# A change to a kernel

A Trainium2 kernel in Tile. Each change is traced through the code before it is run; then its result is given, and at the end why.

## The inputs

From the reference program:

~~~python
kernel_name = 'mk_sandwich_d2_jaxref_r4_96a8b0'
~~~

The reference program's inputs, by name, type and shape:

~~~text
L0_attn_x: float32 [2, 2048, 256]
L0_attn_w_attn: float32 [768, 256]
L0_attn_w_proj: float32 [256, 256]
L0_ffn_gate_w: float32 [8, 256]
L0_ffn_w1: float32 [8, 256, 704]
L0_ffn_w2: float32 [8, 704, 256]
L0_ffn_w3: float32 [8, 256, 704]
L0_ffn_sw1: float32 [256, 384]
L0_ffn_sw2: float32 [384, 256]
L0_ffn_sw3: float32 [256, 384]
L1_attn_Wq: float32 [256, 256]
L1_attn_Wk: float32 [256, 256]
L1_attn_Wv: float32 [256, 256]
L1_attn_Wo: float32 [256, 256]
L1_attn_G1: float32 [256, 16]
L1_attn_G2: float32 [16, 256]
L1_attn_gamma: float32 [256]
L1_attn_beta: float32 [256]
L1_attn_theta: float32 [16, 1, 16]
L1_ffn_wf: float32 [256, 256]
L1_ffn_uf: float32 [256, 256]
L1_ffn_bf: float32 [256]
L1_ffn_wi: float32 [256, 256]
L1_ffn_ui: float32 [256, 256]
L1_ffn_bi: float32 [256]
L1_ffn_wc: float32 [256, 256]
L1_ffn_uc: float32 [256, 256]
L1_ffn_bc: float32 [256]
L1_ffn_wo: float32 [256, 256]
L1_ffn_uo: float32 [256, 256]
L1_ffn_bo: float32 [256]
L1_ffn_in_c: float32 [256]
~~~

## The kernel

This version passes the check below. Parts that the changes do not touch are left out, as marked.

~~~python
import math
from contextlib import ExitStack
import concourse.bass as bass
import concourse.tile as tile
from concourse import mybir
from concourse._compat import with_exitstack
from concourse.masks import make_identity
F32 = mybir.dt.float32
I32 = mybir.dt.int32
AF = mybir.ActivationFunctionType
ALU = mybir.AluOpType
AX = mybir.AxisListType
PSUM = bass.MemoryType.PSUM
P = 128
D = 256
NT = 32
NU = 16
NBLK = 8
E = 8
HID = 704
SHID = 384
BS = 256
SS = 128
NL, NM = 32, 8
NX = 4
# ... lines 26 to 34 stand in the diff
    ("d5", 6), ("ao_ap", 4), ("k2", 5), ("G1", 5), ("Y1", 5), ("cq", 2), ("pt2", 3), ("cp0", 3),
    ("ao_ad", 4), ("rn_st", 4), ("d7", 6), ("an_ap", 1), ("sc", 2), ("k3", 5), ("cp1", 3),
    ("rn_pw", 4), ("mx0", 2), ("xt", 1), ("cp2", 3), ("pt3", 3), ("xc", 1), ("d3", 6),
    ("rn_nr", 4), ("cp3", 3), ("rn_ap", 4), ("sb0", 2), ("ex0", 2), ("mx1", 2), ("v", 2),
    ("sb1", 2), ("py", 3), ("X2", 5), ("mx2", 2), ("d6", 6), ("cy", 3), ("k4", 5), ("rx", 4),
    ("kp", 5), ("d2", 6), ("po", 3), ("an_pw", 0), ("G2", 5), ("mx3", 2), ("sb2", 2), ("sm0", 2),
    ("d4", 6), ("Y2", 5), ("k5", 5), ("ex1", 2), ("rc", 4), ("sm1", 2), ("ex2", 2), ("pn0", 2),
    ("sb3", 2), ("X0", 4), ("cv", 2), ("ex3", 2), ("d0", 5), ("pl", 4), ("pn1", 2), ("ao_st", 3),
# ... lines 43 to 48 stand in the diff
    ("cq1", 2), ("pn0", 3), ("ps", 2), ("tk0", 2), ("ck1", 2), ("cn_pw", 1), ("cn_nr", 1),
    ("os0", 3), ("cn_ap", 1), ("g1", 0), ("po", 3), ("co_pw", 4), ("g2", 0), ("ck0", 2),
    ("xt", 1), ("dl", 2), ("sd", 2), ("co_nr", 4), ("xc", 1), ("gt", 3), ("pe1", 2), ("tq0", 2),
    ("g0", 0), ("co_ap", 4), ("qk0", 1), ("ci_st", 3), ("et13", 2), ("cq0", 2), ("qk1", 1),
    ("ci_pw", 3), ("et12", 2), ("et10", 2), ("et11", 2), ("s1", 0), ("sq0", 1), ("s0", 0),
    ("vz0", 1), ("ci_nr", 3), ("sq1", 1), ("z0", 1), ("pe0", 2), ("co_ad", 4), ("v0", 1),
    ("rk0", 1), ("rk1", 1), ("ci_ap", 3), ("bo_st", 0), ("bo_pw", 0), ("ga", 3), ("rq1", 1),
    ("bo_nr", 0), ("vz1", 1), ("bo_ap", 0), ("rq0", 1), ("pn1", 2), ("et00", 2),
# ... lines 57 to 62 left out
def interleave(gens):
    gens = list(gens)
    while gens:
        left = []
        for g in gens:
            try:
                next(g)
                left.append(g)
            except StopIteration:
                pass
        gens = left
def skewed(items, stages, fillers={}):
    for tick in range(len(items) + len(stages) - 1):
        gens = []
        for s in range(len(stages) - 1, -1, -1):
            if 0 <= tick - s < len(items):
                gens.append(stages[s](items[tick - s]))
        if tick in fillers:
            gens.append(fillers[tick])
        interleave(gens)
def flow(items, order, pieces):
    last = max(lag for _, lag in order)
    for tick in range(len(items) + last):
        for name, lag in order:
            if 0 <= tick - lag < len(items):
                yield name, tick - lag
                pieces[name](items[tick - lag])
def pieces_of(pieces):
    def put(*index):
        def named(fn):
            if not index:
                pieces[fn.__name__] = fn
            for i in index:
                pieces[f"{fn.__name__}{i}"] = lambda it, i=i: fn(it, i)
# ... lines 97 to 107 left out
):
    nc = tc.nc
    const = ctx.enter_context(tc.tile_pool(name="const", bufs=1))
    xpool = ctx.enter_context(tc.tile_pool(name="xres", bufs=1))
    wpool = ctx.enter_context(tc.tile_pool(name="wts", bufs=2))
    small = ctx.enter_context(tc.tile_pool(name="small", bufs=8))
    xs = []
    for u in range(NU):
        xu = xpool.tile([P, 2, D], F32, name=f"x{u}")
        xs.append(xu)
# ... lines 118 to 134 left out
    def ln_stats(srcs, nm, eps=EPS, act=False):
        n = len(srcs)
        mv = small.tile([P, n, 2], F32, name=f"mv_{nm}", tag="mv")
        for i, s in enumerate(srcs):
# ... lines 139 to 152 left out
    def ln_apply(dst, src, stats, i):
        mv, rs, nm_rs = stats
        if nm_rs is not None:
# ... lines 156 to 162 left out
    def load_shared(i):
        wa = wpool.tile([P, 2, 2 * HID], F32, name=f"was{i}", tag="wa")
        wb = wpool.tile([P, 6, D], F32, name=f"wbs{i}", tag="wb")
# ... lines 166 to 175 left out
    def load_up(b, ev):
        wa = wpool.tile([P, 2, 2 * HID], F32, name=f"wa{b}", tag="wa")
        w1e = w1[bass.ds(ev, 1)].rearrange("o (k p) f -> p (o k) f", p=P)
        w3e = w3[bass.ds(ev, 1)].rearrange("o (k p) f -> p (o k) f", p=P)
        nc.sync.dma_start(out=wa[:, :, 0:HID], in_=w1e)
        nc.sync.dma_start(out=wa[:, :, HID : HID + 64], in_=w3e[:, :, 640:HID])
        nc.sync.dma_start(out=wa[:, :, HID + 64 : 2 * HID], in_=w3e[:, :, 0:640])
        return wa
    def load_down(b, ev):
        wb = wpool.tile([P, 6, D], F32, name=f"wb{b}", tag="wb")
        w2e = w2[bass.ds(ev, 1)]
        nc.sync.dma_start(
            out=wb[:, 0:5, :],
            in_=w2e[:, 0:640, :].rearrange("o (c p) d -> p (o c) d", p=P),
        )
        for h in range(2):
            nc.sync.dma_start(
                out=wb[64 * h : 64 * h + 64, 5, :],
                in_=w2e[:, 640:HID, :].rearrange("o p d -> p (o d)"),
            )
        return wb
    dram = ctx.enter_context(tc.tile_pool(name="rows", bufs=1, space=bass.MemoryType.DRAM))
    xg_d = dram.tile([NS, D], F32, name="xg_d")
    yg_d = dram.tile([NL * BS + NM * SS, D], F32, name="yg_d")
    ysh_d = dram.tile([NT * P, D], F32, name="ysh_d")
    th_d = dram.tile([4, 4, 16], F32, name="th_d")
    wts = [const.tile([P, NT], F32, name=f"wt{i}") for i in range(2)]
    slots = [const.tile([P, NT], I32, name=f"slot{i}") for i in range(2)]
# ... lines 204 to 207 left out
            on = pool.tile([P, D], F32, name=f"on_{nm}_{t}", tag="on", bufs=2)
            ln_apply(on, po[:, t, :], stats, t)
            nc.gpsimd.tensor_tensor(xs[u][:, t, :], xs[u][:, t, :], on, ALU.add)
    S2 = {u: {} for u in range(NU)}
    pieces = {}
    piece = pieces_of(pieces)
    def norm_pieces(pieces, S2, nm, src, dst, eps=EPS):
# ... lines 215 to 223 left out
        def power(u):
            rs = small.tile([P, 2], F32, name=f"rs_{nm}{u}", tag="rs")
            nc.gpsimd.tensor_tensor(rs, S2[u][nm][1], nhalf[:, :2], ALU.pow)
            S2[u][nm].append(rs)
        def shift(u):
# ... lines 229 to 231 left out
            S2[u][nm].append(nr)
        def apply(u):
            _, _, rs, nr = S2[u].pop(nm)
            to, of = dst(u), src(u)
            for t in range(2):
                nc.scalar.activation(
                    to[:, t, :], of[:, t, :], AF.Identity,
# ... lines 239 to 243 left out
    def fy(u):
        y = kb.tile([P, 2, D], F32, name=f"k_y{u}", tag="k_y", bufs=3)
        nc.sync.dma_start(
            out=y, in_=ysh_d[u * 256 : (u + 1) * 256, :].rearrange("(t p) d -> p t d", p=P)
# ... lines 248 to 250 left out
    def g(u, n):
        t, i = n // 2, n % 2
        rows = kb.tile([P, D], F32, name=f"k_g{u}_{n}", tag="k_g", bufs=6)
        nc.gpsimd.indirect_dma_start(
            out=rows,
            out_offset=None,
            in_=yg_d[:, :],
            in_offset=bass.IndirectOffsetOnAxis(
                ap=yslots[i][:, 2 * u + t : 2 * u + t + 1], axis=0
            ),
        )
        S2[u]["g", n] = rows
# ... lines 263 to 278 left out
    xrow = const.tile([P, NT, D], F32, name="xrow")
    table = [
        xrow[:, 2 * j : 2 * j + 2, :].rearrange("p a b -> p (a b)") for j in range(NT // 2)
    ]
    xt_stack = ExitStack()
    xtp = xt_stack.enter_context(tc.tile_pool(name="xtp", bufs=1))
    xnT = [xtp.tile([P, 2, 512], F32, name=f"xnT{i}") for i in range(NBLK)]
    lg = xtp.tile([P, NT, E], F32, name="lg")
# ... lines 287 to 292 stand in the diff
        wp = ph.enter_context(tc.tile_pool(name="a_w", bufs=1, side="right"))
        ab = ph.enter_context(tc.tile_pool(name="a_sb", bufs=2, side="right"))
        ps_mm = ph.enter_context(tc.tile_pool(name="a_mm", bufs=4, space=PSUM))
        ps_s = ph.enter_context(tc.tile_pool(name="a_s", bufs=4, space=PSUM))
        load_x(0)
# ... lines 298 to 304 left out
        for u in range(1, NU):
# ... lines 306 to 308 left out
        for i in range(3):
            vb = wp.tile([P, 2, 2, 8, 2, 16], F32, name=f"vbd{i}")
            vbds.append(vb)
        nc.vector.memset(vbds[0], 0.0)
        S = {u: {} for u in range(NU)}
        firsts = {}
        first = pieces_of(firsts)
        def rows_of(u):
            return xrow[:, 2 * u : 2 * u + 2, :]
        norm_pieces(firsts, S, "an", lambda u: xs[u], rows_of)
        def turn_unit(src, nm):
            pt = ps_mm.tile([P, 2, 256], F32, name=nm, tag="a_mm")
# ... lines 321 to 333 left out
        def project(u, nm, col0):
            pq = ps_mm.tile([P, 2, 256], F32, name=f"a_p{nm}{u}", tag="a_mm")
# ... lines 336 to 361 left out
        def v(u):
            pv = ps_mm.tile([P, 2, 8, 2, 16], F32, name=f"a_pv{u}", tag="a_mm")
# ... lines 364 to 401 left out
        def mx(u, g):
            m = small.tile([P, 8], F32, name=f"a_mx{u}_{g}", tag="mx")
            nc.vector.tensor_reduce(m, S[u]["s"][g], AX.X, ALU.max)
            S[u]["m", g] = m
        @first(0, 1, 2, 3)
        def sb(u, g):
            pr = ab.tile([P, 8, 64], F32, name=f"a_p{u}_{g}", tag="a_p", bufs=4)
            nc.vector.tensor_tensor(
                pr, S[u]["s"][g], S[u].pop(("m", g)).unsqueeze(2).to_broadcast([P, 8, 64]),
# ... lines 411 to 417 left out
        def sm(u, g):
            tot = small.tile([P, 8], F32, name=f"a_sm{u}_{g}", tag="sm")
            nc.vector.tensor_reduce(tot, S[u]["p", g], AX.X, ALU.add)
# ... lines 421 to 424 left out
        def pn(u, g):
            to = ab.tile([P, 8, 64], F32, name=f"a_pn{u}_{g}", tag="a_pn", bufs=4)
            nc.gpsimd.tensor_tensor(
                to, S[u].pop(("p", g)),
                S[u].pop(("ri", g)).unsqueeze(2).to_broadcast([P, 8, 64]), ALU.mult,
            )
            S[u]["pn", g] = to
        @first(0, 1, 2, 3)
        def pt(u, g):
            to = ps_mm.tile([P, 4, P], F32, name=f"a_pt{u}_{g}", tag="a_mm")
            pn = S[u].pop(("pn", g))
            for c in range(4):
                nc.tensor.transpose(
                    to[:, c, :], pn[:, 2 * c : 2 * c + 2, :].rearrange("p a b -> p (a b)"),
# ... lines 439 to 446 left out
        def py(u):
            to = ps_mm.tile([P, 2, 256], F32, name=f"a_py{u}", tag="a_mm")
# ... lines 449 to 475 left out
        norm_pieces(firsts, S, "ao", lambda u: S[u]["po"], rows_of)
        @first()
        def ao_ad(u):
# ... lines 479 to 482 left out
        norm_pieces(firsts, S, "rn", lambda u: xs[u], rows_of)
# ... lines 484 to 487 left out
        def rx(u):
            S[u]["rx"] = turn_unit(rows_of(u), f"r_xt{u}")
        @first()
        def rc(u):
            nc.scalar.copy(turned(u), S[u].pop("rx"))
        @first()
        def pl(u):
            to = ps_mm.tile([P, 2, E], F32, name=f"r_pl{u}", tag="a_mm")
# ... lines 496 to 499 left out
                        start=(k == 0), stop=(k == 1),
                    )
            S[u]["pl"] = to
        @first()
        def lc(u):
# ... lines 505 to 517 stand in the diff
                    col0 = i * SHID + c * P
                    for k in range(2):
                        nc.tensor.matmul(
                            to[:, i, :], ws_up[:, k, col0 : col0 + P], turned(b)[:, k, :],
                            start=(k == 0), stop=(k == 1),
                        )
            else:
                for t in range(2):
                    for i in range(3):
                        nc.tensor.matmul(
                            to[:, t, :], H[b, i][:, t * P : (t + 1) * P], ws_down[:, i, :],
                            start=(i == 0), stop=(i == 2),
                        )
            H[b, c, "p"] = to
# ... lines 532 to 539 stand in the diff
            else:
                nc.scalar.activation(turned(b), H[b, c, "p"], AF.Copy, scale=0.5)
                nc.sync.dma_start(
                    out=ysh_d[b * 256 : (b + 1) * 256, :].rearrange("(t p) d -> p t d", p=P),
                    in_=turned(b),
                )
# ... lines 546 to 552 stand in the diff
                )
                nc.vector.tensor_tensor(H[b, c], H[b, c], to[:, 1, :], ALU.mult)
# ... lines 555 to 564 stand in the diff
        def later_constants():
            for f in range(4):
                nc.sync.dma_start(
                    out=th_d[f], in_=theta.rearrange("(i s d) f -> f s i d", i=4, s=2)[f, 0]
                )
            for vb in vbds[1:]:
                nc.gpsimd.memset(vb, 0.0)
            nc.gpsimd.memset(zero, 0.0)
            nc.sync.dma_start(
                out=xg_d[E * REG : NS, :].rearrange("(p r) d -> p r d", p=P),
                in_=zero.unsqueeze(1).to_broadcast([P, BS // P, D]),
            )
            for dst, step, base in ((prio, -1, E), (region, REG, 0), (bidx, 1, 0)):
# ... lines 578 to 581 left out
            nc.gpsimd.memset(before, 1.0)
            nc.gpsimd.affine_select(
                out=before, in_=before, compare_op=ALU.is_ge, fill=0.0, base=-1,
                pattern=[[1, P]], channel_multiplier=-1,
            )
# ... lines 587 to 593 stand in the diff
            ts = slice(t0, t0 + n)
            sh = [P, n, E]
            def wide(ap):
                return ap.unsqueeze(2).to_broadcast(sh)
            def col(nm):
                return wp.tile([P, 8], F32, name=f"{nm}{g}", tag=nm)[:, 0:n]
            def full(nm):
                return wp.tile([P, 8, E], F32, name=f"{nm}{g}", tag=nm)[:, 0:n, :]
            def per_tile(ap):
                return ap.unsqueeze(1).to_broadcast(sh)
            lgs = lg[:, ts, :]
            m0 = col("rt_m0")
            nc.vector.tensor_reduce(m0, lgs, AX.X, ALU.max)
            sc = full("rt_sc")
            nc.vector.tensor_tensor(sc, lgs, wide(m0), ALU.subtract)
            yield
            nc.scalar.activation(sc, sc, AF.Exp)
            yield
            s0 = col("rt_s0")
            nc.vector.tensor_reduce(s0, sc, AX.X, ALU.add)
            r0 = col("rt_r0")
            nc.vector.reciprocal(r0, s0)
            nc.vector.tensor_tensor(sc, sc, wide(r0), ALU.mult)
            def best(src, m, eq, nm):
                nc.vector.tensor_reduce(m, src, AX.X, ALU.max)
# ... lines 619 to 621 left out
                nc.vector.tensor_reduce(q, eq, AX.X, ALU.max)
                nc.vector.tensor_tensor(eq, eq, wide(q), ALU.is_equal)
            one, two = (pick[:, ts, :] for pick in picks)
            best(sc, wts[0][:, ts], one, "a")
            yield
            rest = full("rt_rest")
            nc.vector.scalar_tensor_tensor(rest, one, -2.0, sc, ALU.mult, ALU.add)
            best(rest, wts[1][:, ts], two, "b")
            yield
            both = full("rt_both")
            nc.vector.tensor_tensor(both, one, two, ALU.add)
            cum = wp.tile([P, 9, E], F32, name=f"rt_cum{g}", tag="rt_cum", bufs=2)
# ... lines 634 to 638 left out
            yield
            pr = ps_mm.tile([P, n * E], F32, name=f"rt_rank{g}", tag="a_mm")
            nc.tensor.matmul(pr, before, flat2(both), start=True, stop=False)
            nc.tensor.matmul(pr, ones, flat2(cum[:, 0:n, :]), start=False, stop=True)
            yield
            slot = full("rt_slot")
            nc.vector.tensor_tensor(
                slot, pr.rearrange("p (t e) -> p t e", e=E), per_tile(region), ALU.add
            )
            for i, pick in enumerate((one, two)):
                own = full(f"rt_own{i}")
                nc.vector.tensor_tensor(own, pick, slot, ALU.mult)
# ... lines 651 to 699 stand in the diff
                    ends[:, :, e : e + 1], ends[:, :, e - 1 : e], num[:, :, e : e + 1], ALU.add
# ... lines 701 to 717 stand in the diff
                nth, of, float(REG // BS), nth, ALU.mult, ALU.add
            )
            nc.vector.tensor_scalar(
                nth, nth, float(E * REG // BS), float(BS), ALU.min, ALU.mult
            )
# ... lines 723 to 742 stand in the diff
            )
# ... lines 744 to 768 stand in the diff
            nc.vector.scalar_tensor_tensor(
                to_big, to_big, float(BS), region, ALU.mult, ALU.subtract
            )
            nc.vector.tensor_tensor(to_few, few_end, few, ALU.subtract)
            nc.vector.tensor_scalar(to_few, to_few, extra, float(SS), ALU.add, ALU.mult)
            nc.vector.tensor_scalar(to_few, to_few, float(NL * BS), None, ALU.add)
            nc.vector.tensor_tensor(to_few, to_few, start, ALU.subtract)
            nc.vector.tensor_tensor(to_few, to_few, to_big, ALU.subtract)
# ... lines 777 to 784 stand in the diff
                nc.gpsimd.memset(apart, 0.0)
                unit = sends[u][n // 4]
                send(2 * unit + n // 2 % 2, n % 2)
        with tc.manual_schedule(
            engines={
                mybir.EngineType.PE, mybir.EngineType.DVE, mybir.EngineType.Activation,
                mybir.EngineType.Pool,
            }
        ):
            begun = False
            for name, u in flow(list(range(NU)), ORDER_A, firsts):
# ... lines 796 to 810 stand in the diff
        kview = lambda ap, n: ap.rearrange("p (k f) -> p k f", k=n)
        w_qk, w_vz = kview(wl[:, 0:1024], 2), kview(wl[:, 1024:2048], 2)
        for i, src in enumerate((wq, wk)):
            once = src.rearrange("(k p) (h s d) -> k s p h d", p=P, s=2, d=16)
            for k in range(2):
# ... lines 816 to 829 left out
        for i, src in enumerate((gamma, beta, bo)):
            nc.sync.dma_start(
                out=wm[:, 768 + i * D : 1024 + i * D], in_=src.partition_broadcast(P)
            )
        return wl, wm, kview
    kb = ctx.enter_context(tc.tile_pool(name="take", bufs=2, side="right"))
# ... lines 836 to 852 left out
    for i in range(3):
        vz = kb.tile([P, 2, 8, 3, 16], F32, name=f"c_v{i}")
        nc.gpsimd.memset(vz, 0.0)
        vzs.append(vz)
    with ExitStack() as ph:
        yp = ph.enter_context(tc.tile_pool(name="b_y", bufs=1, side="right"))
        hp = ph.enter_context(tc.tile_pool(name="b_h", bufs=2, side="right"))
        ps_up = ph.enter_context(tc.tile_pool(name="b_up", bufs=3, space=PSUM))
# ... lines 861 to 869 stand in the diff
            allow_small_or_imprecise_dtypes=True,
        )
        def angle_piece(i):
            j, s = i // 2, i % 2
            dst = table[j].rearrange("p (h s d) -> p h s d", s=2, d=16)[:, :, s, :]
            ang = hp.tile([P, D], F32, name=f"ang{i}", tag="ang", bufs=1)
            nc.vector.tensor_scalar(ang, th, pos[:, j : j + 1], None, ALU.mult)
# ... lines 877 to 887 left out
            nc.vector.tensor_tensor(
                dst, ang.rearrange("p (h d) -> p h d", d=16),
                kk.rearrange("p (h d) -> p h d", d=16), ALU.add,
            )
            if i % 8 == 7:
# ... lines 893 to 899 stand in the diff
                pg = ps_up.tile([P, 2, BS], F32, name=f"spg{u}_{c}", tag="up")
                for i in range(2):
                    col0 = i * SHID + c * P
                    for k in range(2):
                        nc.tensor.matmul(
                            pg[:, i, :], ws_up[:, k, col0 : col0 + P], xt[:, k, :],
                            start=(k == 0), stop=(k == 1),
                        )
                sg = hp.tile([P, BS], F32, name=f"ssg{u}_{c}", tag="sg", bufs=3)
                nc.scalar.activation(sg, pg[:, 0, :], AF.Silu)
                h = hp.tile([P, BS], F32, name=f"sh{u}_{c}", tag="h", bufs=10)
                nc.vector.tensor_tensor(h, sg, pg[:, 1, :], ALU.mult)
                H[c] = h
                return
            for t in range(2):
                pd = ps_d.tile([P, 2, D], F32, name=f"spd{u}_{t}", tag="pd")[:, 0, :]
                for i in range(3):
                    nc.tensor.matmul(
                        pd, H[i][:, t * P : (t + 1) * P], ws_down[:, i, :],
                        start=(i == 0), stop=(i == 2),
# ... lines 920 to 927 stand in the diff
                got = yp.tile([P, 3, NT], F32, name=f"rt_got{i}")
                for k in range(3):
                    nc.vector.tensor_tensor(
                        own, pick, moves[:, k, :].unsqueeze(1).to_broadcast([P, NT, E]),
                        ALU.mult,
                    )
                    nc.vector.tensor_reduce(got[:, k, :], own, AX.X, ALU.add)
                nc.vector.tensor_tensor(got[:, 2, :], sfs[i], got[:, 2, :], ALU.is_ge)
                nc.vector.tensor_tensor(got[:, 2, :], got[:, 2, :], got[:, 1, :], ALU.mult)
                nc.vector.tensor_tensor(got[:, 0, :], got[:, 0, :], got[:, 2, :], ALU.add)
                nc.vector.tensor_tensor(yslots[i], got[:, 0, :], sfs[i], ALU.add)
        def row_of(b):
            return nc.values_load(
                row0[0:1, b : b + 1], engines=[mybir.EngineType.SP],
# ... lines 942 to 961 stand in the diff
            for k in range(2):
                for t in range(nt):
                    nc.tensor.transpose(
                        pt[:, k, t * P : (t + 1) * P], xg[:, t, k * P : (k + 1) * P], ident
                    )
            xt = hp.tile([P, 2, BS], F32, name=f"xgT{b}", tag="xgT")
            nc.scalar.copy(xt[:, :, 0 : nt * P], pt[:, :, 0 : nt * P])
            return xt
        def up(b, nt, wa, xt):
            n = nt * P
            hs = []
            for c in range(5):
                pg = ps_up.tile([P, 2, BS], F32, name=f"pg{b}_{c}", tag="up")
                for i, col0 in enumerate((c * P, HID + 64 + c * P)):
# ... lines 976 to 980 left out
                sg = hp.tile([P, BS], F32, name=f"sg{b}_{c}", tag="sg", bufs=3)
                nc.scalar.activation(sg[:, 0:n], pg[:, 0, 0:n], AF.Silu)
                h = hp.tile([P, BS], F32, name=f"h{b}_{c}", tag="h", bufs=10)
                nc.vector.tensor_tensor(h[:, 0:n], sg[:, 0:n], pg[:, 1, 0:n], ALU.mult)
                hs.append(h)
            pg = ps_up.tile([P, BS], F32, name=f"pgt{b}", tag="up")
# ... lines 987 to 991 left out
            sg = hp.tile([P, BS], F32, name=f"sgt{b}", tag="sg", bufs=3)
# ... lines 993 to 996 left out
            if nt == 2:
                nc.scalar.activation(sg[64:128, P:BS], pg[0:64, P:BS], AF.Silu)
                nc.vector.tensor_tensor(
                    ht[64:128, :], sg[64:128, P:BS], pg[64:128, P:BS], ALU.mult
                )
            hs.append(ht)
            return hs
        def down(b, nt, wb, hs):
            pds = [
                ps_d.tile([P, 2, D], F32, name=f"pd{b}_{t}", tag="pd")[:, 0, :]
                for t in range(nt)
            ]
            for t in range(nt):
# ... lines 1010 to 1014 left out
            for t in range(nt):
                r = slice(64 * t, 64 * t + 64)
                nc.tensor.matmul(pds[t], hs[5][r, :], wb[r, 5, :], start=False, stop=True)
            yo = hp.tile([P, 2, D], F32, name=f"yo{b}", tag="row", bufs=6)
            for t in range(nt):
                nc.vector.tensor_copy(yo[:, t, :], pds[t])
            r0 = b * BS if b < NL else NL * BS + (b - NL) * SS
            nc.sync.dma_start(
                out=yg_d[r0 : r0 + nt * P, :].rearrange("(t p) d -> p t d", p=P),
                in_=yo[:, 0:nt, :],
            )
        def expert_of(b):
            return nc.values_load(
                owner[0:1, b : b + 1], engines=[mybir.EngineType.SP],
                min_val=0, max_val=E - 1,
                skip_runtime_bounds_check_because="clamped where it is computed",
            )
        line = []
        for i in range(NL):
# ... lines 1034 to 1043 stand in the diff
                ev = expert_of(line[i + 1][0])
                was.append(load_up(i + 1, ev))
# ... lines 1046 to 1051 stand in the diff
                xts.append(x_cols(*line[i + 1], rows[i + 1]))
            if i < 32:
                angle_piece(i)
            if i == 32:
                place_results()
            if pending is not None:
                down(*pending)
            if i + 1 < NB:
                wbs.append(load_down(i + 1, ev))
            pending = (*line[i], wbs[i], hs)
# ... lines 1062 to 1064 left out
        manual.close()
        manual.enter_context(tc.manual_schedule())
        wl, wm, kview = second_weights()
        def until(name, item=0):
            while todo_next[0] != (name, item):
                todo_next[0] = next(todo)
        def gate_product():
            w_g1 = kview(wl[:, 2560:2592], 2)
            pt = ps_t.tile([16, 2, P], F32, name="g1t", tag="xt")
            for k in range(2):
                nc.tensor.transpose(pt[:, k, :], w_g1[:, k, :], ident)
            g1t = wm[0:16, 0:256].rearrange("p (k f) -> p k f", k=2)
            nc.scalar.copy(g1t, pt)
            pg = ps_t.tile([P, 2, D], F32, name="g12", tag="xt")
            for k in range(2):
                nc.tensor.matmul(
                    pg[:, k, :], g1t[:, k, :], wm[0:16, 512:768], start=True, stop=True
# ... lines 1082 to 1101 stand in the diff
    )
    gam, bet, bo_b = wm[:, 768:1024], wm[:, 1024:1280], wm[:, 1280:1536]
    fl = wpool.tile([P, 2 * 2 * HID], F32, name="wl3", tag="wa")
    fm = wpool.tile([P, 6 * D], F32, name="wl4", tag="wb")
    w_x = [kview(fl[:, i * 512 : (i + 1) * 512], 2) for i in range(3)]
    w_c = [kview(fl[:, i * 512 : (i + 1) * 512], 2) for i in (3, 4)]
    w_c.append(kview(fm[:, 0:512], 2))
# ... lines 1109 to 1114 left out
    with ExitStack() as ph:
        cb = ph.enter_context(tc.tile_pool(name="c_sb", bufs=2))
        ps_mm = ph.enter_context(tc.tile_pool(name="c_mm", bufs=2, space=PSUM))
        ps_e = ph.enter_context(tc.tile_pool(name="c_e", bufs=4, space=PSUM))
        ps_n = ph.enter_context(tc.tile_pool(name="c_n", bufs=1, space=PSUM))
        ps_s = ph.enter_context(tc.tile_pool(name="c_s", bufs=1, space=PSUM))
        states = {0: [], 1: []}
        @piece()
        def xt(u):
            pt = ps_mm.tile([P, 2, 256], F32, name=f"c_xt{u}", tag="c_mm")
# ... lines 1125 to 1130 left out
            S2[u].update(pt=pt, kn={}, qT={}, kT={}, et={}, o={})
# ... lines 1132 to 1136 left out
        def project(u, t, nm, w):
            pq = ps_mm.tile([P, 512], F32, name=f"c_p{nm}{u}_{t}", tag="c_mm")
# ... lines 1139 to 1171 left out
        def rotate(eng, dst, src, u, t):
            p = u % 8
            eng.tensor_tensor(
                dst.rearrange("p (h s d) -> p h s d", s=2, d=16),
                src.rearrange("p (h d) -> p h d", d=16).unsqueeze(2).to_broadcast(
# ... lines 1177 to 1190 left out
        def turn(u, t, nm, src):
            pk = ps_mm.tile([P, 4, P], F32, name=f"c_{nm}{u}_{t}", tag="c_mm")
# ... lines 1193 to 1226 left out
        def et(u, ti):
            t, i = int(ti[0]), int(ti[1])
            masked = cb.tile([P, 4, P], F32, name=f"c_et{u}_{t}_{i}", tag="c_et", bufs=8)
            nc.vector.tensor_tensor(
                masked, S2[u]["pe", t][i], causal.unsqueeze(1).to_broadcast([P, 4, P]),
# ... lines 1232 to 1248 left out
        def dl(u):
# ... lines 1250 to 1252 left out
            nc.vector.tensor_tensor(
                st[:, 0:n], pst[:, 0:n],
                diag.rearrange("p f a d -> p f (a d)").unsqueeze(1).to_broadcast(
# ... lines 1256 to 1270 left out
        def pn(u, t):
            out_t = ps_n.tile([P, 2, P], F32, name=f"c_pn{u}_{t}", tag="c_n")
            chunk = 2 * (u % 8) + t
            last = 2 if chunk else 1
            for h in range(2):
                for step in range(last + 1):
                    for c in range(4):
# ... lines 1278 to 1287 left out
                        nc.tensor.matmul(
                            out_t[32 * c : 32 * c + 32, h, :], lhs, rhs,
                            start=(step == 0), stop=(step == last),
                        )
            S2[u]["pn", t] = out_t
        @piece(0, 1)
        def os(u, t):
            o = cb.tile([P, 2, P], F32, name=f"c_os{u}_{t}", tag="c_os", bufs=3)
            nc.scalar.copy(o, S2[u].pop(("pn", t)))
            S2[u]["o"][t] = o
        @piece()
        def po(u):
            out_t = ps_mm.tile([P, 2, D], F32, name=f"c_po{u}", tag="c_mm")
# ... lines 1301 to 1330 left out
        for _ in todo:
            pass
        manual.close()
    with ExitStack() as ph:
        dcs = ph.enter_context(tc.tile_pool(name="d_c", bufs=1))
        db = ph.enter_context(tc.tile_pool(name="d_sb", bufs=2))
        ps_mm = ph.enter_context(tc.tile_pool(name="d_mm", bufs=2, space=PSUM))
        ps_g = ph.enter_context(tc.tile_pool(name="d_g", bufs=3, space=PSUM))
        ps_o = ph.enter_context(tc.tile_pool(name="d_o", bufs=3, space=PSUM))
        vec = dcs.tile([P, 4, 2], F32, name="vec")
        for i, src in enumerate((bf, bi, bc, in_c)):
# ... lines 1342 to 1344 left out
        pb = ps_mm.tile([P, 3, 2], F32, name="d_pb", tag="d_mm")
# ... lines 1346 to 1354 left out
        S = {}
        def d_norm(p):
            S[p] = {"xt": []}
            for b in range(2):
# ... lines 1359 to 1363 left out
                yield
                pt = ps_mm.tile([P, 2, 256], F32, name=f"d_xt{u}", tag="d_mm")
# ... lines 1366 to 1373 left out
                S[p]["xt"].append(xt)
        def gates(p, step):
            xt = S[p]["xt"][step]
            got = []
            for g in range(3):
                pg = ps_g.tile([P, 2, 256], F32, name=f"d_pg{p}_{step}_{g}", tag="d_g")
                for m in range(2):
# ... lines 1381 to 1385 left out
                    for i, (a, r) in enumerate(prods):
# ... lines 1387 to 1393 left out
                got.append(gt)
                yield
            f, i, g = got
# ... lines 1397 to 1408 left out
        def d_first(p):
            yield from gates(p, 0)
        def d_second(p):
            yield from gates(p, 1)
        def d_out(p):
            yield
            yield
# ... lines 1416 to 1425 left out
            nc.vector.tensor_tensor(
                cu, pc, bo_b.unsqueeze(1).to_broadcast([P, 2, D]), ALU.add
            )
            yield
            for b in range(2):
# ... lines 1431 to 1448 left out
                yield
            del S[p]
        skewed(list(range(8)), [d_norm, d_first, d_second, d_out])
def _laid_out(a):
# ... lines 1453 to 1458 left out
    th = np.broadcast_to(a["L1_attn_theta"].reshape(4, 4, 1, 16), (4, 4, 2, 16))
    return {
# ... lines 1461 to 1478 left out
        "theta": c(th.transpose(1, 2, 3, 0).reshape(128, 4)),
# ... lines 1480 to 1493 left out
def kernel(**inputs):
# ... lines 1495 to 1497 left out
    from concourse import mybir as _mybir
    from concourse.bass_utils import run_bass_kernel_spmd as _run
    nc = _bacc.Bacc("TRN2", target_bir_lowering=False, num_devices=1)
    arrays, args = {}, []
    for name, a in _laid_out({k: _np.asarray(v) for k, v in inputs.items()}).items():
        a = _np.ascontiguousarray(a)
        arrays[f"in_{name}_dram"] = a
        args.append(
# ... lines 1506 to 1509 left out
    args.append(
# ... lines 1511 to 1516 left out
~~~

## The check

Each version is built for the chip and then run in the instruction-level simulator with its race detector on. The run must end, and the outputs must be finite and agree with the reference within bounds. A version can fail by a data race, a semaphore race, a deadlock, NaN or inf, wrong values, a read of memory that it has not written, or a refusal by the build. The simulator fills memory that was never written with NaN and refuses most reads of bytes that still belong to an earlier tile. Tile gives a tile its slot at its first write; tiles of one tag take their slots in the order in which the code first writes them, while other ready work may be reordered; a deadlock over slots is found when the kernel is built. The race detector takes semaphore waits and drains, with what follows from them, as order. Queue order serves between TensorE's matmuls and transposes, except in the row-tile case below; on another engine it does not order a compute instruction's write after an earlier compute instruction's read, whatever the distance. It also counts as data races, when nothing orders them, two engines on one PSUM bank and 32-partition quadrant, reads included; two matmuls from different row tiles of one tiling mode into one bank and quadrant; and two Pool instructions in which different Q7 cores both read or both write the same 16 partitions, the cores being counted from each operand's start partition. A wait on an engine's compute instruction covers its earlier compute instructions. Most reads of SBUF or PSUM bytes last written under another tensor's name are refused, padding included.

## Change 1, to the kernel above

~~~diff
--- before.py
+++ after.py
@@ -26,9 +26,10 @@
 NB = NL + NM
 REG = 4352
 NS = E * REG + BS
-GROUPS = (4, 4, 4, 2, 1, 1)
+GROUPS = (4, 4, 2, 2, 2, 1, 1)
+NZ = 14
 NSA = 12
-NSD = 14
+NSD = 13
 EPS = 1e-5
 ORDER_A = (
     ("X1", 5), ("kx", 5), ("pt0", 3), ("an_nr", 1), ("pn3", 3), ("pt1", 3), ("an_st", 0),
@@ -43,6 +44,12 @@
     ("k", 1), ("ao_pw", 3), ("G0", 4), ("sm2", 2), ("Y0", 4), ("ck", 1), ("lc", 4), ("pn2", 2),
     ("ao_nr", 3), ("k1", 4), ("d1", 5), ("sm3", 2), ("q", 1),
 )
+TAIL_A = (
+    "X1.14 ao_ap.15 kx.14 ao_ad.15 G1.14 k2.14 X2.14 d2.13 rn_st.15 rn_pw.15 G2.14 rn_nr.15 "
+    "rn_ap.15 d3.13 d6.13 k3.14 X0.15 rx.15 k4.14 kp.14 rc.15 pl.15 G0.15 k5.14 d7.13 d4.13 "
+    "d5.13 lc.15 k1.15 kx.15 Y2.14 X1.15 d0.14 d1.14 k2.15 G1.15 Y0.15 k3.15 d2.14 d3.14 "
+    "k4.15 kp.15 Y1.15 X2.15 k5.15 d0.15 d1.15 d2.15 d3.15 G2.15"
+).split()
 ORDER_C = (
     ("fy", 0), ("et02", 3), ("bo_ad", 1), ("et01", 3), ("et03", 3), ("tq1", 2), ("be", 4),
     ("z1", 2), ("v1", 2), ("cn_st", 1), ("tk1", 2), ("os1", 3), ("co_st", 4), ("g3", 0),
@@ -287,6 +294,8 @@
     picks = [xtp.tile([P, NT, E], F32, name=f"rt_pick{i}") for i in range(2)]
     sfs = [xtp.tile([P, NT], F32, name=f"rt_sf{i}") for i in range(2)]
     moves = xtp.tile([P, 3, E], F32, name="rt_moves")
+    region = xtp.tile([P, E], F32, name="region")
+    bidx = xtp.tile([P, NL + NX], F32, name="rt_bidx")
     owner = const.tile([P, NB], I32, name="owner")
     row0 = const.tile([P, NB], I32, name="row0")
     with ExitStack() as ph:
@@ -505,13 +514,10 @@
             nc.vector.tensor_copy(lg[:, 2 * u : 2 * u + 2, :], S[u].pop("pl"))
         H = {}
         def part(u, n):
-            b, c = divmod(3 * u + n, 4)
-            return (b, c) if b < NSD else (None, None)
+            return divmod(3 * u + n, 4)
         @first(0, 1, 2)
         def X(u, n):
             b, c = part(u, n)
-            if b is None:
-                return
             to = ps_s.tile([P, 2, 256], F32, name=f"a_sh{b}_{c}", tag="a_s")
             if c < 3:
                 for i in range(2):
@@ -532,8 +538,6 @@
         @first(0, 1, 2)
         def G(u, n):
             b, c = part(u, n)
-            if b is None:
-                return
             if c < 3:
                 H[b, c] = ab.tile([P, 256], F32, name=f"a_h{b}_{c}", tag="a_h", bufs=5)
                 nc.scalar.activation(H[b, c], H[b, c, "p"][:, 0, :], AF.Tanh, scale=0.5)
@@ -546,7 +550,7 @@
         @first(0, 1, 2)
         def Y(u, n):
             b, c = part(u, n)
-            if b is not None and c < 3:
+            if c < 3:
                 to = H.pop((b, c, "p"))
                 nc.vector.scalar_tensor_tensor(
                     H[b, c], H[b, c], 1.0, to[:, 0, :], ALU.add, ALU.mult
@@ -555,10 +559,8 @@
         def pconst(nm, shape):
             return wp.tile(shape, F32, name=nm)
         prio = pconst("prio", [P, E])
-        region = pconst("region", [P, E])
         before = pconst("rt_before", [P, P])
         ones = pconst("rt_ones", [P, P])
-        bidx = pconst("rt_bidx", [P, NL + NX])
         seen = pconst("rt_seen", [P, E])
         zero = wp.tile([P, D], F32, name="zero")
         apart = wp.tile([P, 1], F32, name="apart")
@@ -587,7 +589,7 @@
             nc.gpsimd.memset(ones, 1.0)
             nc.gpsimd.memset(seen, 0.0)
         counted = [seen]
-        dispatched = []
+        dispatched, zeroed = [], []
         def rank(g):
             t0 = 2 * sum(GROUPS[:g])
             n = 2 * GROUPS[g]
@@ -651,49 +653,65 @@
                 nc.vector.tensor_reduce(sfs[i][:, ts], own, AX.X, ALU.add)
                 nc.vector.tensor_copy(slots[i][:, ts], sfs[i][:, ts])
             yield
+        def data_dep(after, name, why):
+            tc.add_manual_dep(
+                after.ins, name,
+                mybir.DependencyInfo(
+                    mybir.DependencyClass.Sync, mybir.DependencyReason.DATA
+                ),
+                reason=why,
+            )
         def sent_to_rows(dma):
             tc.declare_no_dep(
-                dma.ins, group="dispatch", reason="no two tokens share a slot, no block's tail has one"
+                dma.ins, group="dispatch", reason="no two tokens share a slot, zeros are waited for"
             )
             tc.add_to_no_dep_group("dispatch", dma.ins)
             dispatched.append(dma.ins.name)
         def send(t, i):
-            sent_to_rows(
-                nc.gpsimd.indirect_dma_start(
-                    out=xg_d[:, :],
-                    out_offset=bass.IndirectOffsetOnAxis(ap=slots[i][:, t : t + 1], axis=0),
-                    in_=xrow[:, t, :],
-                    in_offset=None,
-                )
-            )
-        def blocks():
-            row = lambda nm: wp.tile([P, E], F32, name=nm)
-            pn = ps_mm.tile([P, E], F32, name="rt_count", tag="a_mm")
+            dma = nc.gpsimd.indirect_dma_start(
+                out=xg_d[:, :],
+                out_offset=bass.IndirectOffsetOnAxis(ap=slots[i][:, t : t + 1], axis=0),
+                in_=xrow[:, t, :],
+                in_offset=None,
+            )
+            sent_to_rows(dma)
+            if t >= 2 * NZ:
+                for name in zeroed:
+                    data_dep(dma, name, "rows over zeros")
+        def count(nm):
+            pn = ps_mm.tile([P, E], F32, name=nm, tag="a_mm")
             nc.tensor.matmul(pn, ones, counted[0], start=True, stop=True)
-            tail = row("rt_tail")
-            nc.vector.tensor_tensor(tail, pn, region, ALU.add)
+            return pn
+        def zeros():
+            rows = (NU - NZ) * 256 + SS
+            tail = wp.tile([P, E], F32, name="rt_tail")
+            nc.vector.tensor_tensor(tail, count("rt_count"), region, ALU.add)
             tails = wp.tile([P, E], I32, name="rt_tails")
             nc.vector.tensor_copy(tails, tail)
             for e in range(E):
                 at = nc.values_load(
-                    tails[0:1, e : e + 1], engines=[mybir.EngineType.Activation],
-                    min_val=0, max_val=NS - BS,
+                    tails[0:1, e : e + 1], engines=[mybir.EngineType.SP],
+                    min_val=0, max_val=NS - rows,
                     skip_runtime_bounds_check_because="a count is at most the tokens",
                 )
-                sent_to_rows(
-                    nc.scalar.dma_start(
-                        out=xg_d[bass.ds(at, BS), :].rearrange("(t p) d -> p t d", p=P),
-                        in_=zero.unsqueeze(1).to_broadcast([P, BS // P, D]),
-                    )
-                )
-            num = wp.tile([P, 2, E], F32, name="rt_num")
+                dma = nc.sync.dma_start(
+                    out=xg_d[bass.ds(at, rows), :].rearrange("(t p) d -> p t d", p=P),
+                    in_=zero.unsqueeze(1).to_broadcast([P, rows // P, D]),
+                )
+                sent_to_rows(dma)
+                zeroed.append(dma.ins.name)
+        def blocks():
+            row = lambda nm: xtp.tile([P, E], F32, name=nm)
+            pn = count("rt_all")
+            num = xtp.tile([P, 2, E], F32, name="rt_num")
             big, few = num[:, 0, :], num[:, 1, :]
             nc.vector.tensor_scalar(big, pn, 1.0 / BS, -0.5 / BS, ALU.mult, ALU.add)
             nc.vector.tensor_scalar(big, big, MAGIC, -MAGIC, ALU.add, ALU.add)
+            nc.vector.tensor_scalar(big[:, 0:1], big[:, 0:1], 1.0, None, ALU.max)
             in_big = row("rt_in_big")
             nc.vector.tensor_scalar(in_big, big, float(BS), None, ALU.mult)
             nc.vector.tensor_tensor(few, pn, in_big, ALU.is_gt)
-            ends = wp.tile([P, 2, E], F32, name="rt_ends")
+            ends = xtp.tile([P, 2, E], F32, name="rt_ends")
             nc.vector.tensor_copy(ends[:, :, 0:1], num[:, :, 0:1])
             for e in range(1, E):
                 nc.vector.tensor_tensor(
@@ -701,17 +719,19 @@
                 )
             end, few_end = ends[:, 0, :], ends[:, 1, :]
             n = NL + NX
-            past = wp.tile([P, n, E], F32, name="rt_past", tag="rt_wide")
+            yield
+            past = xtp.tile([P, n, E], F32, name="rt_past")
             nc.vector.tensor_tensor(
                 past, end.unsqueeze(1).to_broadcast([P, n, E]),
                 bidx.unsqueeze(2).to_broadcast([P, n, E]), ALU.is_le,
             )
-            of = wp.tile([P, n], F32, name="rt_of")
+            of = xtp.tile([P, n], F32, name="rt_of")
             nc.vector.tensor_reduce(of, past, AX.X, ALU.add)
             nc.vector.tensor_tensor(
                 past, past, big.unsqueeze(1).to_broadcast([P, n, E]), ALU.mult
             )
-            nth = wp.tile([P, n], F32, name="rt_nth")
+            yield
+            nth = xtp.tile([P, n], F32, name="rt_nth")
             nc.vector.tensor_reduce(nth, past, AX.X, ALU.add)
             nc.vector.tensor_tensor(nth, bidx, nth, ALU.subtract)
             nc.vector.scalar_tensor_tensor(
@@ -723,20 +743,21 @@
             nc.vector.tensor_copy(row0[:, 0:NL], nth[:, 0:NL])
             nc.vector.tensor_scalar(of, of, float(E - 1), None, ALU.min)
             nc.vector.tensor_copy(owner[:, 0:NL], of[:, 0:NL])
-            extra = wp.tile([P, 1], F32, name="rt_extra")
+            yield
+            extra = xtp.tile([P, 1], F32, name="rt_extra")
             nc.vector.tensor_scalar(extra, end[:, E - 1 : E], -float(NL), 0.0, ALU.add, ALU.max)
             nc.vector.tensor_scalar(extra, extra, 2.0, None, ALU.mult)
-            half = wp.tile([P, 2, NX, 2], F32, name="rt_half")
+            half = xtp.tile([P, 2, NX, 2], F32, name="rt_half")
             for src, k in ((nth, 0), (of, 1)):
                 for i in range(2):
                     nc.vector.tensor_scalar(
                         half[:, k, :, i], src[:, NL:n], float(SS * i * (1 - k)), None, ALU.add
                     )
-            at = wp.tile([P, NM], F32, name="rt_at")
+            at = xtp.tile([P, NM], F32, name="rt_at")
             nc.vector.tensor_scalar(at, bidx[:, 0:NM], extra, 1.0, ALU.subtract, ALU.add)
             which = row("rt_which")
             nc.vector.tensor_tensor(which, few_end, few, ALU.mult)
-            sel = wp.tile([P, NM, E], F32, name="rt_sel")
+            sel = xtp.tile([P, NM, E], F32, name="rt_sel")
             nc.vector.tensor_tensor(
                 sel, which.unsqueeze(1).to_broadcast([P, NM, E]),
                 at.unsqueeze(2).to_broadcast([P, NM, E]), ALU.is_equal,
@@ -744,25 +765,27 @@
             nc.vector.tensor_tensor(
                 sel, sel, few.unsqueeze(1).to_broadcast([P, NM, E]), ALU.mult
             )
+            yield
             start = row("rt_start")
             nc.vector.tensor_tensor(start, region, in_big, ALU.add)
-            rest = wp.tile([P, 2, NM], F32, name="rt_left")
+            rest = xtp.tile([P, 2, NM], F32, name="rt_left")
             less = row("rt_less")
             nc.vector.tensor_scalar(less, start, -float(E * REG), None, ALU.add)
-            prod = wp.tile([P, NM, E], F32, name="rt_prod")
+            prod = xtp.tile([P, NM, E], F32, name="rt_prod")
             for k, per in ((0, less), (1, bidx[:, 0:E])):
                 nc.vector.tensor_tensor(
                     prod, sel, per.unsqueeze(1).to_broadcast([P, NM, E]), ALU.mult
                 )
                 nc.vector.tensor_reduce(rest[:, k, :], prod, AX.X, ALU.add)
             nc.vector.tensor_scalar(rest[:, 0, :], rest[:, 0, :], float(E * REG), None, ALU.add)
-            is_half = wp.tile([P, NM], F32, name="rt_is_half")
+            is_half = xtp.tile([P, NM], F32, name="rt_is_half")
             nc.vector.tensor_scalar(is_half, bidx[:, 0:NM], extra, None, ALU.is_lt)
             for k, dst in ((0, row0), (1, owner)):
                 hv = half[:, k].rearrange("p a b -> p (a b)")
                 nc.vector.tensor_tensor(hv, hv, rest[:, k, :], ALU.subtract)
                 nc.vector.tensor_tensor(hv, hv, is_half, ALU.mult)
                 nc.vector.tensor_tensor(dst[:, NL:NB], hv, rest[:, k, :], ALU.add)
+            yield
             to_big, to_few = moves[:, 0, :], moves[:, 1, :]
             nc.vector.tensor_copy(moves[:, 2, :], start)
             nc.vector.tensor_tensor(to_big, end, big, ALU.subtract)
@@ -777,8 +800,9 @@
         ranks = {sum(GROUPS[: g + 1]) - 1: rank(g) for g in range(len(GROUPS))}
         for step in ("k1", "kx", "k2", "k3", "k4", "kp", "k5"):
             firsts[step] = lambda u: next(ranks[u]) if u in ranks else None
-        sends = {u: [u - 3] for u in range(3, 12)}
-        sends.update({12: [9, 10], 13: [11, 12], 14: [13, 14], 15: [15]})
+        sends = {u: [u - 3] for u in range(3, 7)}
+        sends.update({7: [4, 5], 8: [6], 9: [7, 8], 10: [9], 11: [10], 12: [11], 13: [12, 13]})
+        sends.update({14: [14], 15: [15]})
         @first(*range(8))
         def d(u, n):
             if n // 4 < len(sends.get(u, ())):
@@ -796,15 +820,15 @@
                 if not begun and name == "mx0":
                     begun = True
                     later_constants()
-            more = [divmod(i, 3) for i in range(4 * NSA, 4 * NSD)]
-            for i, it in enumerate(more):
-                firsts[f"X{it[1]}"](it[0])
-                firsts[f"G{it[1]}"](it[0])
-                if i == 1:
-                    blocks()
-                    firsts[f"Y{more[0][1]}"](more[0][0])
-                if i >= 1:
-                    firsts[f"Y{it[1]}"](it[0])
+                if f"{name}.{u}" == TAIL_A[0]:
+                    break
+                if (name, u) == ("d0", NZ - 1):
+                    zeros()
+            for it in TAIL_A:
+                name, u = it.split(".")
+                firsts[name](int(u))
+            tables = blocks()
+            next(tables)
     def second_weights():
         wl = wpool.tile([P, 2 * 2 * HID], F32, name="wl1", tag="wa")
         wm = wpool.tile([P, 6 * D], F32, name="wl2", tag="wb")
@@ -861,9 +885,6 @@
         ps_d = ph.enter_context(tc.tile_pool(name="b_d", bufs=4, space=PSUM))
         ps_t = ph.enter_context(tc.tile_pool(name="b_t", bufs=1, space=PSUM))
         th = yp.tile([P, D], F32, name="theta")
-        nc.scalar.dma_start(
-            out=th, in_=th_d.rearrange("f i d -> (f i d)").partition_broadcast(P)
-        )
         pos = yp.tile([P, NT // 2], F32, name="pos")
         nc.gpsimd.iota(
             pos, pattern=[[P, NT // 2]], base=0, channel_multiplier=1,
@@ -893,7 +914,14 @@
                 done = xrow[:, i - 7 : i + 1, :]
                 nc.scalar.activation(done, done, AF.Sin)
         manual = ExitStack()
-        manual.enter_context(tc.manual_schedule(engines={mybir.EngineType.DVE}))
+        manual.enter_context(
+            tc.manual_schedule(
+                engines={
+                    mybir.EngineType.PE, mybir.EngineType.DVE, mybir.EngineType.Activation,
+                    mybir.EngineType.SP,
+                }
+            )
+        )
         def shared_part(u, c, H):
             xt = xnT[u // 2][:, :, (u % 2) * 256 : (u % 2) * 256 + 256]
             if c < 3:
@@ -920,8 +948,11 @@
                     )
                 y = kb.tile([P, D], F32, name=f"k_sh{u}_{t}", tag="k_g", bufs=6)
                 nc.vector.tensor_copy(y, pd)
+                H[3, t] = y
+        def shared_out(u, H):
+            for t in range(2):
                 r0 = (2 * u + t) * P
-                nc.sync.dma_start(out=ysh_d[r0 : r0 + P, :], in_=y)
+                nc.sync.dma_start(out=ysh_d[r0 : r0 + P, :], in_=H[3, t])
         def place_results():
             own = yp.tile([P, NT, E], F32, name="rt_mine")
             for i, pick in enumerate(picks):
@@ -942,20 +973,15 @@
                 min_val=0, max_val=NS - BS,
                 skip_runtime_bounds_check_because="clamped where it is computed",
             )
-        def x_rows(b, nt):
+        def x_rows(b, nt, at=None):
+            at = row_of(b) if at is None else at
             xg = hp.tile([P, 2, D], F32, name=f"xg{b}", tag="row", bufs=6)
             got = nc.sync.dma_start(
                 out=xg[:, 0:nt, :],
-                in_=xg_d[bass.ds(row_of(b), nt * P), :].rearrange("(t p) d -> p t d", p=P),
+                in_=xg_d[bass.ds(at, nt * P), :].rearrange("(t p) d -> p t d", p=P),
             )
             for name in dispatched:
-                tc.add_manual_dep(
-                    got.ins, name,
-                    mybir.DependencyInfo(
-                        mybir.DependencyClass.Sync, mybir.DependencyReason.DATA
-                    ),
-                    reason="a block's rows come from any token",
-                )
+                data_dep(got, name, "a block's rows come from any token")
             return xg
         def x_cols(b, nt, xg):
             pt = ps_t.tile([P, 2, BS], F32, name=f"xgt{b}", tag="xt")
@@ -1034,10 +1060,19 @@
             line.append((i, 2))
             if i % 4 == 3:
                 line.append((NL + i // 4, 1))
-        ev = expert_of(line[0][0])
-        was, wbs = [load_up(0, ev)], [load_down(0, ev)]
-        rows = [x_rows(*line[0]), x_rows(*line[1])]
+        was, wbs = [load_up(0, 0)], [load_down(0, 0)]
+        rows = [x_rows(*line[0], 0)]
+        H = {}
+        for c in range(4):
+            shared_part(NSA, c, H)
+            next(tables, None)
+        for _ in tables:
+            pass
+        nc.sync.dma_start(
+            out=th, in_=th_d.rearrange("f i d -> (f i d)").partition_broadcast(P)
+        )
         xts = [x_cols(*line[0], rows[0])]
+        rows.append(x_rows(*line[1]))
         pending = None
         for i in range(NB):
             if i + 1 < NB:
@@ -1046,6 +1081,8 @@
             else:
                 ws_up, ws_down = load_shared(1)
             hs = up(*line[i], was[i], xts[i])
+            if i == 0:
+                shared_out(NSA, H)
             if i + 2 < NB:
                 rows.append(x_rows(*line[i + 2]))
             if i + 1 < NB:
@@ -1082,20 +1119,27 @@
                 )
             nc.scalar.copy(kview(wl[:, 1024:2048], 2)[:, :, D : 2 * D], pg)
         todo_next = [next(todo)]
-        H = [{}, {}]
-        shared_part(NU - 2, 0, H[0])
-        until("s1")
-        for c in range(1, 4):
-            shared_part(NU - 2, c, H[0])
-        shared_part(NU - 1, 0, H[1])
-        until("bo_pw")
-        shared_part(NU - 1, 1, H[1])
+        H = [{}, {}, {}]
+        def shared(i, c):
+            shared_part(NSD + i, c, H[i])
+            if c == 3:
+                shared_out(NSD + i, H[i])
+        for c in range(4):
+            shared(0, c)
+        shared(1, 0)
+        shared(1, 1)
+        until("bo_st")
+        shared(1, 2)
+        until("bo_nr")
+        shared(1, 3)
+        gate_product()
         until("bo_ad")
-        shared_part(NU - 1, 2, H[1])
-        gate_product()
+        shared(2, 0)
         until("cn_pw")
-        shared_part(NU - 1, 3, H[1])
+        shared(2, 1)
         until("xt")
+        shared(2, 2)
+        shared(2, 3)
     xt_stack.close()
     w_qk, w_vz, w_o = (
         kview(wl[:, 0:1024], 2), kview(wl[:, 1024:2048], 2), kview(wl[:, 2048:2560], 2)
~~~

### Trace

1. The hunks in order.
- `GROUPS` gets seven groups, `NZ = 14`, `NSD` goes from 14 to 13.
- `TAIL_A`: a hand-written order for the last pieces of phase A.
- `region` and `bidx` move from pool `wp` to `xtp`.
- `part`, `X`, `G`, `Y` lose the `None` guard.
- `send` gains waits on `zeroed`; `zeros()` writes 640 zero rows per expert into `xg_d` from SP; `blocks()` becomes a generator with tiles in `xtp`; its PSUM tile `rt_all` comes from `a_mm`; `big[:, 0:1]` is raised to at least 1.
- `sends` is rescheduled.
- The flow breaks at `X1.14`, `zeros()` runs when `d0.13` is yielded, before that piece runs, one section of `blocks()` runs in phase A.
- The `th` load moves to SP; phase B orders PE, DVE, ACT, SP by hand.
- `shared_out` is split off; `x_rows` takes `at`; block 0 uses expert 0, row 0; shared unit 12 runs before the loop.
- Units 13 to 15 run after the loop.

2. Coverage of `TAIL_A`. The last lag is 6. `X1` is first in `ORDER_A` with lag 5, so `X1.14` is the first piece of tick 19; it is yielded before it runs, and `TAIL_A` runs it. Left at that point: lag 4 for unit 15, lag 5 for 14 and 15, lag 6 for 13 to 15. Lag 4: `ao_ap, ao_ad, rn_*, rx, X0, rc, pl, G0, Y0, lc, k1` of unit 15 all appear; `rn_st` to `rn_ap` precede `rx`, then `rc`, `pl`, `lc`. `d0`, `d1` of 14 and 15 appear; `d2` to `d7` of 13 and `d2`, `d3` of 14 and 15 appear; `d4` to `d7` of 14 and 15 do nothing, since `len(sends) = 1`. `Y1.14` is `divmod(43,4) = (10,3)` and `Y2.15` is `(11,3)`: both empty as `c < 3` fails. `X2.14`, `X0.15`, `X1.15` fill `H[11,0..2]` through `Y2.14`, `Y0.15`, `Y1.15`, all before `X2.15`. Lines 43 onward show no further piece of lag 4 or more that is missing.

3. Ranks before sends. Groups end at units 3, 7, 9, 11, 13, 14, 15. A rank has six yields, so seven calls fit; the sixth call writes `slots`. Sorting by position: tick u+4 holds `k1` (late); tick u+5 holds `kx, k2, k3, k4, kp, k5`, so `kp` writes the slots, ahead of `d0` in the same tick. `d0.u` at tick u+5 sends unit `sends[u][0]`: `d0.3` unit 0 needs rank 3, tick 8, closed. `d0.7` unit 4 needs rank 7 at tick 12, closed. `d0.9` sends unit 7, and `d4.9` (tick 15) unit 8 needs rank 9, tick 14. `d0.11` unit 10 needs rank 11, tick 16. `d0.13` unit 12 needs rank 13, tick 18. In the tail `kp.14` precedes `d0.14` and `kp.15` precedes `d0.15`. Units 0 to 15 are each sent once. The widest group has n = 8, matching `[P, 8, E]`.

4. The count in `zeros()`. It is called when `d0.13` is yielded, tick 18, after `k4`, `kp`, `k5` of rank 13. `cum` is built in the fourth call (`k3`), and `k3.14` comes only in the tail. The update of `counted` lies in lines 634 to 638, left out; it precedes the fifth call by position, so the count covers units 0 to 13.

5. Do the zeros hit live rows? They cover `[region + c14, region + c14 + 640)`. Tokens of units 0 to 13 sit below `c14`, so sends of units 12 and 13, unordered with the zeros, touch other rows. Units 14 and 15 (`t >= 28`) land inside and are ordered by `data_dep(dma, name, "rows over zeros")`; `zeroed` is full before `d0.14` is traced. Overflow into the next region: c14 ≤ 3584, and 3584 + 640 = 4224 ≤ 4352. The largest `at` is 7·4352 + 3584 = 34048, under `NS - rows` = 34432.

6. Does 640 cover every row read? With count c, `big` = round((c − 0.5)/256); rows read run to 256·big, plus 128 when `c > in_big`. For c = 256k + r: r ≤ 128 reads to 256k + 128 at most, r > 128 reads to 256(k+1). The tail past c is under 128. With c ≤ c14 + 512 the end is under c14 + 640. For expert 0 forced to `big` ≥ 1 the read ends at 256 ≤ c14 + 640. No NaN row is gathered, and `dispatched` includes the zero DMAs, so `x_rows` waits on them.

7. Block 0 without tables. `end[0] ≥ 1` gives `of[0] = 0` and `nth[0] = 0`, agreeing with `load_up(0, 0)` and row 0, if `region` for expert 0 is 0 (base 0 in `later_constants`). The forced block adds at most one; `sum(big)` stays within NL + NX = 36: 8192/256 = 32, seven other experts round up by under a half each, and with c0 small the forced block adds one, total under 32 + 3.5 + 1, so at most 36.

8. Does the suspended generator reach closed pools? `pn` in `a_mm` is read by `big` and by `few = is_gt(pn, in_big)`, both before the first `yield`, inside phase A. Later sections read `bidx`, `region`, `in_big`, `ends`, `moves`, all in `xtp`, which closes after phase B. The count `rt_all` is traced after `k3.15`, hence final. Four `next(tables, None)` and the `for` drain the five remaining sections before `row_of(1)` and `expert_of(1)` load `row0` and `owner`.

9. Weight slots. Tags `wa`, `wb` have two slots. Unit 12 reads the first `ws_up`, `ws_down` in one slot; `wa0`, `wb0` take the other. `wa1` needs the shared slot, released once unit 12's matmuls end; those need `xnT`, the weights, ACT and DVE, and precede `up(0)` on PE. No cycle arises. Units 13 to 15 use `load_shared(1)`, and `second_weights` holds the other slot, `manual_schedule()` being re-entered there.

10. SP in program order. The sequence is `wa0`, `wb0`, `xg0` (waits on Pool sends), `th`, `xg1`, `wa1`, `shared_out`, `xg2`, `wb1`. `wa1` waits on PE work issued earlier; `shared_out` waits on DVE copies issued earlier. Each wait points backward in trace order. Tag `row` has six slots; at most `xg(i+1)`, `xg(i+2)` and two `yo` are live. `k_g` holds two tiles until `shared_out`, with six slots. In phase A SP's loads of `tails` wait on DVE at tick 18, and the `ysh_d` stores behind them hold no slot that DVE needs earlier, `turned(b)` being their source.

11. Late shared parts. `shared(1,0)`, `(1,1)` hold two `h` tiles of ten. The `k_g` gathers `g0` to `g3` interleave with two `y` tiles per unit, each stored at once at `c == 3`. `ysh_d` of units 13 to 15 is written long before `fy` of those units is traced. `ps_up` has three slots, each freed by its own multiply. `th` is written before `angle_piece(0)`; the angle writes into `xrow` follow the sends that read it through Tile's tracking of that tile. The space total cannot be formed; `xtp` grows by about 2.6 KiB, `past` being 36·8·4 = 1152 bytes.

12. Weighing. No fault follows from the printed lines. The riskiest new access is the scatter of units 14 and 15 over the zeroed rows of `xg_d`, closed by `if t >= 2 * NZ:` with its `data_dep`. Lesser risks are SBUF space and slot order under the wider manual schedule. The forecast is a pass.

Verdict before the run: it passes the check (chance of passing: 70 in 100).

### Result

The version failed with a data race.

~~~text
RaceCondition: Single-core race (core 0)
WRITE(xg_d_100) without proper synchronization with prior op WRITE(xg_d_100) that updates DMAHW7_49 to 80, but this WRITE only waited on DMAHW7_49 >= 32. Both are SDMA packets (numbered per (queue, engine) ring, over the whole run, in the order their producers registered them): prior is packets on HWDGE queue of SP (qSPDynamicHW) engines 0,1,2,3,4,5,6,7,8,9,10,11,12,13,14,15 (#36 on engine 0); current is packet #56 on SWDGE queue 0 (qPoolDynamic) engine 0: different DMA queues, and nothing but a waited semaphore orders packets across queues. Remedy: wait the earlier DMA's semaphore before issu [cut]
Prior Instruction I-4779 :  SP DMACopy wait:S[DMAHW7_49]>=64 out=[dt.float32@xg_d_100_set:R[SP_tmp_19562][[256, 128], [32768, 5], [1, 256]], R64[SP_bcreg1_lo:SP_bcreg1_hi]] in=[dt.float32@zero_177_set:[[256, 128], [0, 5], [1, 256]], R64[SP_bcreg1_lo:SP_bcreg1_hi]] queue=qSPDynamicHW mode=Copy oob_is_err=True cce_op=AluOpType.bypass single_packet=False ant_dge_precooked=True  update:S[DMAHW7_49]+=16
Current Instruction I-4967 :  PL DMACopy wait:S[DVE_49]>=808 out=[dt.float32@xg_d_100_set:[[256, 35072], [1, 256]]] in=[dt.float32@xrow_110_set+7168:[[8192, 128], [1, 256]], dt.int32@slot0_106_set+28:[[32, 128], [1, 1]], R[Pool_last_index_4965]] queue=qPoolDynamic mode=Copy oob_is_err=True cce_op=AluOpType.bypass single_packet=False ant_dge_precooked=False  update:S[DMASW0_49]+=16
~~~

## Trying a fix

The current write reads `xrow` at 7168 and `slot0` at 28. With 7168 / 256 = 28 it is `send(28, 0)`, the first scatter of unit 14. The prior write is one of `zeros()`'s 640-row SP DMAs; it takes DMAHW7_49 from 64 to 80, while the scatter has only 32 behind it. The remedy is cut. Steps 5 and 12 trust `data_dep`, but the printed wait is on DVE_49 alone. Change 1 puts both DMAs through `sent_to_rows`, so the scatter declares no dependence on group "dispatch", to which the zeros belong; that declaration likely discards the manual edge too. `x_rows`, outside the group, adds the same kind of edge. A repair must keep units 14 and 15 undeclared, yet listed in `dispatched`. Ungrouping the zeros instead could tie them to disjoint sends.

~~~diff
--- before.py
+++ after.py
@@ -675,6 +675,8 @@
                 in_offset=None,
             )
-            sent_to_rows(dma)
-            if t >= 2 * NZ:
+            if t < 2 * NZ:
+                sent_to_rows(dma)
+            else:
+                dispatched.append(dma.ins.name)
                 for name in zeroed:
                     data_dep(dma, name, "rows over zeros")
~~~

The four scatters with `t >= 28` no longer declare independence, so the edges to all eight names in `zeroed` should become waits, and Tile's own tracking adds order against earlier writers of `xg_d`. `x_rows` still waits for them through `dispatched`. Every new wait points backward, since the zeros need only rank 13's count, so a deadlock is unlikely. No tile or count changes. The remaining risk is a later fault in phase B that this race hid. Chance of passing: 77 in 100.

The patched version passed the check.

The passing run confirms that the race closes once the scatters with `t >= 28` leave the group; the patched version was not run on a chip. It does not separate the `data_dep` edges from Tile's own tracking of `xg_d`. The try miscounts the late scatters: `d0` to `d3` of units 14 and 15 send eight, not four. The patch adds more order than needed: through Tile's tracking of `xg_d` the eight are also ordered with one another and after the earlier scatters, although all these scatters write disjoint rows. "A repair must keep units 14 and 15 undeclared" is too strong: taking the zeros out of the group would also part the pair.

## Why change 1 failed

Here only a waited completion semaphore orders the two DMAs, the earlier on SP's queue and the later on Pool's; the Trainium skill, "DMA: Bandwidth & Descriptors", gives the wait on the first DMA's completion semaphore as the rule. Before the change no such wait was needed: `blocks()` began the zeros at the count of all tokens, so every row in the group was disjoint. On a chip the zeros could land last and erase a token's row (not run).

The trace in hindsight. Step 5 went wrong: units 14 and 15 "land inside and are ordered by `data_dep(dma, name, "rows over zeros")`". Step 12 named this access as the riskiest and closed it on the same line. The trace assumed that the manual edge survives, and never read it against `sent_to_rows(dma)`, called just before it in `send` and also in `zeros()`. In `x_rows` the same helper is called on a DMA with no such declaration; the patched version puts the late scatters in that position.

Steps 3 and 4 miscount, and step 8 rests on the same count. `rank` has seven yields in the printed lines, not six; the update of `counted` is in left-out lines 634 to 638, in the same call as `cum`. `cum` is built in the fifth call, `k4`, and `slots` are written in the seventh, `k5`, not `kp`. Their conclusions on this order stand, since `k5` precedes `d0` in `ORDER_A`, `k5.14` and `k5.15` precede `d0.14` and `d0.15` in `TAIL_A`, `k4.14` comes only in `TAIL_A`, after `zeros()`, and `blocks()` is traced after `k4.15`.

To carry over. When a change makes two DMAs of one `declare_no_dep` group write the same rows, check whether both are still in that group, and count a manual dependency between them as order only if a wait comes of it. Retest the group's stated reason against the new row ranges.
